# A change to a kernel

A Trainium2 kernel in Tile. Each change is traced through the code before it is run; then its result is given, and at the end why.

## The inputs

From the reference program:

~~~python
kernel_name = 'mk_conv_preact_d4_conv_nhwc96_2ac7f2'
~~~

The reference program's inputs, by name, type and shape:

~~~text
x: float32 [8, 64, 64, 96]
L0_conv_in_proj_w: float32 [384, 96]
L0_conv_conv_w: float32 [192, 1, 3, 3]
L0_conv_conv_b: float32 [192]
L0_conv_x_proj_weight: float32 [4, 38, 192]
L0_conv_dt_projs_weight: float32 [4, 192, 6]
L0_conv_dt_projs_bias: float32 [4, 192]
L0_conv_A_logs: float32 [768, 16]
L0_conv_Ds: float32 [768]
L0_conv_ln_gamma: float32 [192]
L0_conv_ln_beta: float32 [192]
L0_conv_out_proj_w: float32 [96, 192]
L1_conv_in_proj_w: float32 [384, 96]
L1_conv_conv_w: float32 [192, 1, 3, 3]
L1_conv_conv_b: float32 [192]
L1_conv_x_proj_w: float32 [4, 38, 192]
L1_conv_A_logs: float32 [4, 6]
L1_conv_Ds: float32 [4, 6, 32]
L1_conv_dt_bias: float32 [4, 6]
L1_conv_ln_w: float32 [192]
L1_conv_ln_b: float32 [192]
L1_conv_out_proj_w: float32 [96, 192]
L2_conv_in_proj_w: float32 [384, 96]
L2_conv_conv_w: float32 [192, 1, 3, 3]
L2_conv_conv_b: float32 [192]
L2_conv_x_proj_weight: float32 [4, 38, 192]
L2_conv_dt_projs_weight: float32 [4, 192, 6]
L2_conv_dt_projs_bias: float32 [4, 192]
L2_conv_A_logs: float32 [768, 16]
L2_conv_Ds: float32 [768]
L2_conv_out_norm_w: float32 [192]
L2_conv_out_norm_b: float32 [192]
L2_conv_out_proj_w: float32 [96, 192]
L3_conv_W1: float32 [384, 96]
L3_conv_b1: float32 [384]
L3_conv_W2: float32 [96, 384]
L3_conv_b2: float32 [96]
L3_conv_coef: float32 [384, 3]
~~~

## The kernel

This version passes the check below. Parts that the changes do not touch are left out, as marked.

~~~python
from contextlib import ExitStack
import numpy as np
import concourse.bass as bass
import concourse.tile as tile
from concourse import mybir
from concourse._compat import with_exitstack
F32 = mybir.dt.float32
AF = mybir.ActivationFunctionType
ALU = mybir.AluOpType
PSUM = bass.MemoryType.PSUM
DRAM = bass.MemoryType.DRAM
H = W = 64
L = H * W
DM = 96
NST = 16
RK = 6
XR = RK + 2 * NST
K = 4
LC = 512
NCH = L // LC
NCG = 6
NSG = 4
Q = 128
NQ = L // Q
HID = 384
C_IN = 0
C_XP = C_IN + 384
C_OUT = C_XP + K * 2 * XR
C_CW = C_OUT + 192
C_CB = C_CW + 18
C_D = C_CB + 2
C_G = C_D + 8
# ... lines 33 to 38 stand in the diff
K_TF = K_ID + 128
K_TB = K_TF + 128
K_UF = K_TB + 128
K_UB = K_UF + 128
# ... lines 43 to 49 stand in the diff
    tc: tile.TileContext,
    x: bass.AP,
    w0: bass.AP,
    dt0: bass.AP,
    dx0: bass.AP,
    a0: bass.AP,
    w1: bass.AP,
# ... lines 57 to 63 left out
    b3: bass.AP,
    consts: bass.AP,
    out: bass.AP,
):
    nc = tc.nc
    batch = x.shape[0]
    wp = ctx.enter_context(tc.tile_pool(name="weights", bufs=1))
    def resident(name, src, shape):
        t = wp.tile(shape, F32, name=name)
        nc.sync.dma_start(t, src)
        return t
    cst = resident("cst", consts, [128, K_ALL])
    w0s = resident("w0s", w0, [DM, C_ALL])
    a0s = resident("a0s", a0, [128, K * 24])
    w1s = resident("w1s", w1, [DM, C_ALL])
    r1s = resident("r1s", r1.partition_broadcast(128), [128, 48])
    w2s = resident("w2s", w2, [DM, C_ALL])
# ... lines 81 to 87 stand in the diff
    tris = (cst[:, K_TF : K_TF + 128], cst[:, K_TB : K_TB + 128])
    past = (cst[:, K_UF : K_UF + 128], cst[:, K_UB : K_UB + 128])
# ... lines 90 to 99 stand in the diff
        nc.scalar.activation(a, a, AF.Exp)
        nc.vector.tensor_scalar_mul(a, a, -1.0)
    def skip_sum(name, w):
        d = wp.tile([DM, 2], F32, name=name)
        nc.vector.tensor_add(d, w[:, C_D : C_D + 2], w[:, C_D + 2 : C_D + 4])
        nc.vector.tensor_add(d, d, w[:, C_D + 4 : C_D + 6])
        nc.vector.tensor_add(d, d, w[:, C_D + 6 : C_D + 8])
# ... lines 107 to 110 left out
    coef = w3bs[:, 3 * DM + 3 : 3 * DM + 12].rearrange("p (m j) -> p m j", m=3)
    lin = wp.tile([128, 3], F32, name="lin")
    nc.vector.tensor_mul(lin, coef[:, :, 2], b1)
    nc.vector.tensor_add(lin, lin, coef[:, :, 1])
    b2 = wp.tile([128, DM], F32, name="b2")
    with (
        tc.tile_pool(name="setup", bufs=2) as sp,
        tc.tile_pool(name="setup_ps", bufs=1, space=PSUM) as pp,
    ):
        wdts = []
        for i, (dtw, dtx) in enumerate(((dt0, dx0), (dt2, dx2))):
            left = sp.tile([RK, K * 192], F32, name="left")
            nc.sync.dma_start(left, dtx)
            right = sp.tile([RK, K * 192], F32, name="right")
            nc.sync.dma_start(right, dtw)
            wdt = wp.tile([DM, K, 2, 192], F32, name=f"wdt{i}")
            for k in range(K):
                pw = pp.tile([DM, 2, 192], F32, name="pw", bufs=2)
                for hf in range(2):
                    nc.tensor.matmul(
                        pw[:, hf, :],
                        left[:, k * 192 + hf * 96 : k * 192 + hf * 96 + 96],
                        right[:, k * 192 : k * 192 + 192],
                        start=True,
                        stop=True,
# ... lines 136 to 145 stand in the diff
    def group_norm(sp, pp, xs, tag):
        stats = sp.tile([DM, 8, 6], F32, name="stats")
        for j in range(8):
            nc.vector.bn_stats(stats[:, j, :], xs[:, j * 512 : (j + 1) * 512])
        mv = sp.tile([DM, 2], F32, name="mv")
        nc.vector.bn_aggr(mv, stats)
        pm = pp.tile([DM, 512], F32, name="pm", tag=tag)
        nc.tensor.matmul(pm[:, 0:1], group, mv[:, 0:1], start=True, stop=True)
        sb = sp.tile([DM, 2], F32, name="sb")
        dev = sp.tile([DM, 1], F32, name="dev")
# ... lines 156 to 159 left out
        pv = pp.tile([DM, 512], F32, name="pv", tag=tag)
        nc.tensor.matmul(pv[:, 0:1], group, dev, start=True, stop=True)
        nc.scalar.activation(dev, pv[:, 0:1], AF.Sqrt, bias=eps[:DM])
        nc.vector.reciprocal(sb[:, 0:1], dev)
        nc.vector.scalar_tensor_tensor(
            sb[:, 1:2], sb[:, 1:2], -1.0, sb[:, 0:1], ALU.mult, ALU.mult
        )
        return sb
    def load(pool, xd):
        xs = pool.tile([DM, L], F32, name="xs", bufs=1)
        for j in range(4):
            s = slice(j * 1024, (j + 1) * 1024)
            nc.sync.dma_start(xs[:, s], xd[:, s])
        return xs
    def front(sp, xd, w, u):
        with (
            tc.tile_pool(name="front", bufs=2) as fp,
            tc.tile_pool(name="front_ps", bufs=4, space=PSUM) as pp,
        ):
            xs = load(fp, xd)
            sb = group_norm(sp, pp, xs, "pf")
# ... lines 181 to 186 left out
            for j in range(8):
                xn = fp.tile([DM, 512], F32, name="xn")
                nc.gpsimd.tensor_scalar(
                    xn, xs[:, j * 512 : (j + 1) * 512], sb[:, 0:1], sb[:, 1:2], ALU.mult, ALU.add
# ... lines 191 to 213 left out
    def back(xd, w, sb, y):
        with (
            tc.tile_pool(name="back", bufs=2) as bp,
            tc.tile_pool(name="back_ps", bufs=2, space=PSUM) as pp,
        ):
            xs = load(bp, xd)
            for j in range(8):
# ... lines 221 to 228 left out
                pv = pp.tile([DM, 512], F32, name="pv")
# ... lines 230 to 271 left out
        nc.scalar.activation(v_abs, v_abs, AF.Exp, scale=-1.0)
# ... lines 273 to 277 left out
    def view(t, wh, at, n):
        if not wh:
            return t[:, at : at + n]
        return t.rearrange("p (h w) -> p w h", w=64)[:, at // 64 : (at + n) // 64, :]
    def cut(t, wh):
        return t.rearrange("p (w h) -> p w h", h=64) if wh else t
    def selective_scan(w, wdt, a, u, y):
        xproj = w[:, C_XP : C_XP + K * 2 * XR].rearrange("p (k j r) -> p k j r", k=K, j=2)
# ... lines 286 to 293 left out
        with (
            tc.tile_pool(name="dram", bufs=2, space=DRAM) as dp,
            tc.tile_pool(name="chunk", bufs=2) as cp,
            tc.tile_pool(name="soft", bufs=1) as tp,
            tc.tile_pool(name="scan", bufs=3) as gp,
            tc.tile_pool(name="state", bufs=2) as stp,
            tc.tile_pool(name="p_misc", bufs=1, space=PSUM) as pmp,
            tc.tile_pool(name="p_du", bufs=1, space=PSUM) as pup,
            tc.tile_pool(name="p_da", bufs=3, space=PSUM) as pap,
            tc.tile_pool(name="p_y", bufs=1, space=PSUM) as pyp,
            tc.manual_schedule(),
        ):
            made = {}
            def prepare(i):
                k, c = steps[i]
                wh, at = k % 2 == 1, c * LC
                uv = [view(u[:, hf, :], wh, at, LC) for hf in range(2)]
                m = made[i] = {}
                pb = pmp.tile([128, 2, LC], F32, name="pb", tag="misc")
                for hf in range(2):
                    nc.tensor.matmul(
                        pb[:32, 0, :],
                        xproj[:, k, hf, RK:XR],
                        uv[hf],
# ... lines 318 to 320 left out
                yield
                bcs = tp.tile([32, LC], F32, name="bcs")
                nc.scalar.copy(bcs, pb[:32, 0, :])
                bcd = dp.tile([32, LC], F32, name="bcd")
                nc.sync.dma_start(bcd, bcs)
                pv = pmp.tile([128, 2, LC], F32, name="pv", tag="misc")
                pv = pv[:DM]
                delta = tp.tile([DM, 2, LC], F32, name="delta")
                av = tp.tile([DM, 2, LC], F32, name="av")
                for hf in range(2):
                    for hi in range(2):
                        nc.tensor.matmul(
                            pv[:, hf, :],
                            wdt[:, k, hi, hf * 96 : hf * 96 + 96],
                            uv[hi],
# ... lines 336 to 338 left out
                    yield
                    bias = w[:, C_DTB + 2 * k + hf : C_DTB + 2 * k + hf + 1]
                    nc.scalar.activation(av[:, hf, :], pv[:, hf, :], AF.Abs, bias=bias)
                    nc.scalar.activation(delta[:, hf, :], pv[:, hf, :], AF.Relu, bias=bias)
                m["bc"] = bc = cp.tile([128, 2 * NSG, LC], F32, name="bc")
                src = bcd.rearrange("(j n) l -> n j l", n=4)
                for n in range(4):
                    nc.sync.dma_start(
                        bc[32 * n : 32 * n + 32],
                        src[n : n + 1].to_broadcast([32, 2 * NSG, LC]),
# ... lines 349 to 355 stand in the diff
                nc.scalar.activation(pv, pv, AF.Ln)
                yield
                nc.vector.tensor_sub(pv, pv, av)
                nc.vector.tensor_add(delta, delta, pv)
                dd = dp.tile([192, LC], F32, name="dd")
                m["dx"] = []
                for hf in range(2):
                    nc.sync.dma_start(dd[hf * 96 : hf * 96 + 96], delta[:, hf, :])
                    dx = cp.tile([128, 3, LC], F32, name="dx", bufs=3)
                    src = dd[hf * 96 : hf * 96 + 96].rearrange("(q c) l -> c q l", c=32)
                    for n in range(4):
                        nc.sync.dma_start(dx[32 * n : 32 * n + 32], src)
                    m["dx"].append(dx)
                m["du"] = du = tp.tile([DM, 2, LC], F32, name="du")
                for hf in range(2):
                    nc.gpsimd.tensor_mul(
                        cut(du[:, hf, :], wh), cut(delta[:, hf, :], wh), uv[hf]
                    )
                dud = dp.tile([32, 2, LC], F32, name="dud")
                nc.sync.dma_start(dud, du[64:96])
                m["du2"] = du2 = cp.tile([128, 2, LC], F32, name="du2")
                for n in range(4):
                    nc.sync.dma_start(du2[32 * n : 32 * n + 32], dud)
            def spread(t):
                m, hf = made[t // units], t % units // NSG
                m["pu"] = pu = pup.tile([128, 2, LC], F32, name="pu")
                for q in range(2):
                    rows = slice(32 * q, 32 * q + 32)
                    nc.tensor.matmul(
                        pu[:, q, :], sel[rows, :], m["du"][rows, hf, :], start=True, stop=True
                    )
            def decays(t):
                m, (k, _) = made[t // units], steps[t // units]
                hf, g = t % units // NSG, t % NSG
                m["da", t] = []
                for q in range(3):
                    da = pap.tile([128, LC], F32, name="da")
                    at = 3 * hf + q
                    nc.scalar.activation(
                        da, m["dx"][hf][:, q, :], AF.Exp, scale=av4[:, k, at, g : g + 1]
                    )
                    m["da", t].append(da)
            def with_b(t):
                m, g = made[t // units], t % NSG
                db = gp.tile([128, 2, LC], F32, name="db", bufs=2)
                nc.vector.tensor_mul(
                    db, m["pu"], m["bc"][:, g : g + 1, :].to_broadcast([128, 2, LC])
                )
                m["db", t] = db
            def with_b2(t):
                m, hf, g = made[t // units], t % units // NSG, t % NSG
                db = gp.tile([128, LC], F32, name="db2")
                nc.gpsimd.tensor_mul(db, m["du2"][:, hf, :], m["bc"][:, g, :])
                m["db2", t] = db
            def total_y(t):
                m, hf, g = made[t // units], t % units // NSG, t % NSG
                hc = m.pop(("hc", t))
                if g == 0:
                    sums.append((pyp.tile([DM, LC], F32, name="py"), hf, steps[t // units]))
                for q in range(3):
                    nc.tensor.matmul(
                        sums[-1][0][32 * q : 32 * q + 32, :],
# ... lines 418 to 422 left out
            def add_y():
                py, hf, (k, c) = sums.pop(0)
                yv = view(y[:, hf, :], k % 2 == 1, c * LC, LC)
                nc.vector.tensor_add(yv, yv, cut(py, k % 2 == 1))
            parts = {}
            for i in range(len(steps)):
                for n in range(8):
                    parts.setdefault(units * (i - 1) - 3 + n, []).append(i)
            going = {}
            def prepare_parts(t):
                for i in parts.get(t, ()):
                    if i not in going:
                        going[i] = prepare(i)
                    next(going[i], None)
# ... lines 437 to 439 left out
            decays(0)
# ... lines 441 to 443 left out
            state = None
            sums = []
            for t in range(total):
# ... lines 447 to 452 left out
                last = 0 if rev else LC - 1
                way = slice(None, None, -1) if rev else slice(None)
                if j == 0:
                    before, state = state, stp.tile([128, 3 * units], F32, name="state")
                if t + 1 < total:
                    decays(t + 1)
# ... lines 459 to 461 left out
                h = gp.tile([128, 3, LC], F32, name="h", bufs=2)
                das, db, db2 = m.pop(("da", t)), m.pop(("db", t)), m.pop(("db2", t))
                for q in range(3):
                    at = 3 * j + q
                    init = 0.0 if first else before[:, at : at + 1]
                    nc.vector.tensor_tensor_scan(
                        h[:, q, way],
                        das[q][:, way],
                        db2[:, way] if q == 2 else db[:, q, way],
                        init,
                        ALU.mult,
                        ALU.add,
                    )
                nc.scalar.copy(state[:, 3 * j : 3 * j + 3], h[:, :, last])
                if t > NSG and g == 1:
                    add_y()
                hc = gp.tile([128, 3, LC], F32, name="hc", bufs=2)
                nc.gpsimd.tensor_mul(
                    hc, h, m["bc"][:, NSG + g : NSG + g + 1, :].to_broadcast([128, 3, LC])
# ... lines 481 to 483 left out
                if t > 0:
                    total_y(t - 1)
                m["hc", t] = hc
                prepare_parts(t)
            total_y(total - 1)
            add_y()
# ... lines 490 to 513 stand in the diff
                            uv = [u[:, hf, c * Q : (c + 1) * Q] for hf in range(2)]
                        else:
                            uc = cp.tile([DM, 2, Q], F32, name="uc")
                            for hf in range(2):
                                nc.gpsimd.tensor_copy(
                                    cut(uc[:, hf, :], True), view(u[:, hf, :], True, c * Q, Q)
                                )
                            uv = [uc[:, hf, :] for hf in range(2)]
                        pt = ptp.tile([128, 192], F32, name="pt")
                        for hf in range(2):
                            nc.tensor.transpose(
                                pt[:, hf * 96 : hf * 96 + 96], uv[hf], ident[:DM, :DM]
                            )
                        nc.scalar.copy(xt[:, c, :], pt)
                        if c % 4 == 0:
                            px = pxp.tile([128, 4, 2, XR], F32, name="px")
                        for hf in range(2):
                            nc.tensor.matmul(
                                px[:, c % 4, :, :],
                                uv[hf],
                                xproj[:, o::2, hf, :],
                                start=(hf == 0),
                                stop=(hf == 1),
# ... lines 537 to 542 stand in the diff
                        nc.vector.tensor_add(
                            t1[:, :, i, :],
                            xd[:, :, i, 0:RK],
                            bias.unsqueeze(1).to_broadcast([128, NQ, RK]),
                        )
                    nc.scalar.activation(dt, t1, AF.Relu)
                    nc.scalar.activation(t1, t1, AF.Abs)
                    softplus(t1, dt, t2)
# ... lines 551 to 667 stand in the diff
            sb = front(lp, xd, w, u)
            y = lp.tile([DM, 2, L], F32, name="y")
            for hf in range(2):
                nc.gpsimd.tensor_scalar_mul(y[:, hf, :], u[:, hf, :], d[:, hf : hf + 1])
            scan(u, y)
            back(xd, w, sb, y)
    def spectral_layer(xd, dst):
        with tc.tile_pool(name="spec", bufs=1) as lp, tc.tile_pool(name="spec2", bufs=2) as sp:
            xs = load(lp, xd)
            xn = lp.tile([DM, L], F32, name="xn")
            xt = lp.tile([64, 64, DM], F32, name="xt", tag="turn")
            x1 = lp.tile([64, 128, DM], F32, name="x1")
            g = lp.tile([128, 128, DM], F32, name="g")
            with tc.tile_pool(name="ps0", bufs=4, space=PSUM) as pp:
                sb = group_norm(lp, pp, xs, "t")
                for j in range(8):
                    s = slice(j * 512, (j + 1) * 512)
                    nc.gpsimd.tensor_scalar(
                        xn[:, s], xs[:, s], sb[:, 0:1], sb[:, 1:2], ALU.mult, ALU.add
                    )
                for h0 in range(0, 64, 4):
                    pt = pp.tile([64, 4, DM], F32, name="pt", tag="t")
                    for i in range(4):
                        nc.tensor.transpose(
                            pt[:, i, :], xn[:, (h0 + i) * 64 : (h0 + i) * 64 + 64], ident[:DM, :DM]
                        )
                    nc.vector.tensor_copy(xt[:, h0 : h0 + 4, :], pt)
                for c0 in range(0, DM, 4):
                    pt = pp.tile([64, 4, 128], F32, name="pt", tag="t")
                    for i in range(4):
                        nc.tensor.matmul(pt[:, i, :], xt[:, :, c0 + i], up, start=True, stop=True)
                    dv = x1[:, :, c0 : c0 + 4].rearrange("p w c -> p c w")
                    if c0 % 8:
                        nc.scalar.copy(dv, pt)
                    else:
                        nc.vector.tensor_copy(dv, pt)
            with (
                tc.tile_pool(name="ps1", bufs=2, space=PSUM) as pp,
                tc.tile_pool(name="ps3", bufs=3, space=PSUM) as ph,
            ):
                for w0_ in range(0, 128, 4):
# ... lines 709 to 711 left out
                    x2 = sp.tile([DM, 4 * 128], F32, name="x2")
                    nc.scalar.copy(x2, p2.rearrange("p a b -> p (a b)"))
                    f = sp.tile([128, 3, 4 * 128], F32, name="f")
                    for m in range(3):
# ... lines 716 to 719 left out
                        nc.scalar.activation(
# ... lines 721 to 723 left out
                            scale=coef[:, m, 2:3],
                            bias=lin[:, m : m + 1],
# ... lines 726 to 742 left out
            with tc.tile_pool(name="ps2", bufs=3, space=PSUM) as pp:
# ... lines 744 to 753 left out
                for h0 in range(0, 64, 4):
# ... lines 755 to 757 left out
                    for i in range(4):
                        nc.tensor.transpose(
                            p7[:, i, :], xs[:, (h0 + i) * 64 : (h0 + i) * 64 + 64], ident[:DM, :DM]
                        )
                    res = sp.tile([64, 4, DM], F32, name="res")
                    nc.scalar.copy(res, p7)
                    nc.vector.tensor_add(res, res, p6)
                    nc.sync.dma_start(dst[:, h0 : h0 + 4, :], res)
    with tc.For_i(0, batch, 1) as b:
        xd = xp.tile([DM, L], F32, name="xd")
        with (
            tc.tile_pool(name="load", bufs=1) as lp,
            tc.tile_pool(name="load_ps", bufs=2, space=PSUM) as pp,
        ):
# ... lines 772 to 777 left out
            for j in range(8):
                pt = pp.tile([DM, 4, 128], F32, name="pt")
                for i in range(4):
                    nc.tensor.transpose(pt[:, i, :], tok[:, 4 * j + i, :], ident)
                xs = lp.tile([DM, 512], F32, name="xs", bufs=2)
                nc.vector.tensor_copy(xs, pt.rearrange("p a b -> p (a b)"))
                nc.sync.dma_start(xd[:, j * 512 : (j + 1) * 512], xs)
        mamba_layer(xd, w0s, dsum[0], lambda u, y: selective_scan(w0s, wdts[0], a0s, u, y))
        mamba_layer(xd, w1s, dsum[1], lambda u, y: chunked_scan(w1s, u, y))
        mamba_layer(xd, w2s, dsum[2], lambda u, y: selective_scan(w2s, wdts[1], a2s, u, y))
        dst = out[bass.ds(b, 1)].rearrange("b h w c -> (b h) w c").rearrange("h w c -> w h c")
        spectral_layer(xd, dst)
def _constants():
    c = np.zeros((128, K_ALL), np.float64)
    m = np.arange(128)
    r, s = m[:, None], m[None, :]
    c[:DM, K_SEL : K_SEL + 128] = r[:DM] % 32 == s % 32
    c[:, K_RED : K_RED + 32] = r % 32 == s[:, :32]
    c[:, K_ID : K_ID + 128] = r == s
    c[:, K_TF : K_TF + 128] = r <= s
# ... lines 798 to 803 stand in the diff
    keep_dn = np.where(f < 32, 1.0, np.where(f == 32, 0.5, 0.0))
    wave = np.cos(2 * np.pi * (m[:, None, None] * (m[None, :, None] - m[None, None, :]) % 128) / 128)
    low_up = np.einsum("k,kij->ij", keep_up, wave) / 128
    low_dn = np.einsum("k,kij->ij", keep_dn, wave) / 128
    c[:64, K_UP : K_UP + 128] = 2 * low_up[:, ::2].T
    c[:, K_DN : K_DN + 64] = low_dn[::2, :].T
    return c.astype(np.float32)
def _halves(v):
    v = np.asarray(v)
    lead = v.shape[:-1]
    v = v.reshape(*lead, 2, DM)
    return np.moveaxis(v, -1, 0).reshape(DM, -1)
def _pack(in_proj, conv_w, conv_b, x_proj, ds, gamma, beta, out_proj, dt_bias=None):
    xproj = np.asarray(x_proj).reshape(K, XR, 2, DM).transpose(3, 0, 2, 1).reshape(DM, -1)
    conv = np.asarray(conv_w).reshape(2, DM, 9).transpose(1, 0, 2).reshape(DM, -1)
    parts = [
        np.asarray(in_proj).T,
        xproj,
        np.asarray(out_proj).reshape(DM, 2, DM).transpose(2, 1, 0).reshape(DM, -1),
        conv,
        _halves(conv_b),
        _halves(np.asarray(ds).reshape(K, 192)),
        _halves(gamma),
        _halves(beta),
        np.zeros((DM, 8), np.float32) if dt_bias is None else _halves(dt_bias),
    ]
    return np.ascontiguousarray(np.concatenate(parts, axis=1))
def _arrays(inputs):
    i = {k: np.asarray(v) for k, v in inputs.items()}
    def selective(p, gamma, beta):
# ... lines 834 to 844 left out
        dtw = np.ascontiguousarray(i[p + "dt_projs_weight"].transpose(2, 0, 1).reshape(RK, K * 192))
        dtx = np.ascontiguousarray(
            i[p + "x_proj_weight"][:, :RK].transpose(1, 0, 2).reshape(RK, K * 192)
# ... lines 848 to 890 left out
def kernel(**inputs):
# ... lines 892 to 895 left out
    for name, a in _arrays(inputs).items():
        a = np.ascontiguousarray(a)
        arrays[f"in_{name}_dram"] = a
        args.append(
            nc.dram_tensor(
# ... lines 901 to 904 left out
    args.append(nc.dram_tensor("out_0_dram", shape, F32, kind="ExternalOutput").ap())
# ... lines 906 to 909 left out
~~~

## The check

Each version is built for the chip and then run in the instruction-level simulator with its race detector on. The run must end, and the outputs must be finite and agree with the reference within bounds. A version can fail by a data race, a semaphore race, a deadlock, NaN or inf, wrong values, a read of memory that it has not written, or a refusal by the build. The simulator fills memory that was never written with NaN and refuses most reads of bytes that still belong to an earlier tile. Tile gives a tile its slot at its first write; tiles of one tag take their slots in the order in which the code first writes them, while other ready work may be reordered; a deadlock over slots is found when the kernel is built.

## Change 1, to the kernel above

~~~diff
--- before.py
+++ after.py
@@ -33,6 +33,7 @@
 C_B = C_G + 2
 C_DTB = C_B + 2
 C_ALL = C_DTB + 8
+LWC = 6 * RK + 2
 K_SEL = 0
 K_RED = K_SEL + 128
 K_ID = K_RED + 32
@@ -43,7 +44,11 @@
 K_GRP = K_UB + 128
 K_UP = K_GRP + 96
 K_DN = K_UP + 128
-K_ALL = K_DN + 64
+K_LW = K_DN + 64
+K_DIA = K_LW + 2 * LWC
+K_S6 = K_DIA + 6
+K_BLK = K_S6 + 96
+K_ALL = K_BLK + 192
 @with_exitstack
 def tile_vision_stack(
     ctx: ExitStack,
@@ -81,7 +86,6 @@
     a2s = resident("a2s", a2, [128, K * 24])
     w3as = resident("w3as", w3a, [DM, HID])
     w3bs = resident("w3bs", w3b, [128, 3 * DM + 12])
-    b3s = resident("b3s", b3.partition_broadcast(128), [128, DM])
     sel = cst[:DM, K_SEL:K_RED]
     red = cst[:, K_RED:K_ID]
     ident = cst[:, K_ID : K_ID + 128]
@@ -90,10 +94,14 @@
     group = cst[:DM, K_GRP : K_GRP + 96]
     up = cst[:64, K_UP : K_UP + 128]
     down = cst[:, K_DN : K_DN + 64]
+    lw_fixed = cst[:, K_LW : K_LW + 2 * LWC].rearrange("p (i r) -> p i r", i=2)
+    heads = cst[:, K_DIA : K_DIA + RK]
+    sel6 = cst[:, K_S6 : K_S6 + 96]
+    block = cst[:DM, K_BLK : K_BLK + 192]
     eps = wp.tile([128, 1], F32, name="eps")
     nc.vector.memset(eps, 1e-5)
-    ones = wp.tile([128, 128], F32, name="ones")
-    nc.vector.memset(ones, 1.0)
+    one = wp.tile([128, 1], F32, name="one")
+    nc.vector.memset(one, 1.0)
     avg = wp.tile([DM, DM], F32, name="avg")
     nc.vector.memset(avg, 1.0 / 192)
     for a in (a0s, a2s, r1s[:, 24:48]):
@@ -136,10 +144,12 @@
                     )
                 nc.vector.tensor_copy(wdt[:, k, :, :], pw)
             wdts.append(wdt)
+        b3s = sp.tile([128, DM], F32, name="b3s")
+        nc.sync.dma_start(b3s, b3.partition_broadcast(128))
         pb = pp.tile([128, DM], F32, name="pb")
         for m in range(3):
             c0 = sp.tile([128, 128], F32, name="c0")
-            nc.vector.tensor_scalar_mul(c0, ones, coef[:, m, 0:1])
+            nc.vector.tensor_copy(c0, coef[:, m, 0:1].to_broadcast([128, 128]))
             nc.tensor.matmul(pb, c0, w2t[:, m, :], start=(m == 0), stop=(m == 2))
         nc.vector.tensor_add(b2, pb, b3s)
     xp = ctx.enter_context(tc.tile_pool(name="residual", bufs=1, space=DRAM))
@@ -349,7 +359,7 @@
                     )
                 yield
                 nc.scalar.activation(av, av, AF.Exp, scale=-1.0)
-                nc.scalar.activation(pv, av, AF.Identity, bias=ones[:DM, 0:1])
+                nc.scalar.activation(pv, av, AF.Identity, bias=one[:DM])
                 yield
                 nc.vector.scalar_tensor_tensor(av, pv, -1.0, av, ALU.add, ALU.subtract)
                 yield
@@ -490,24 +500,29 @@
     def chunked_scan(w, u, y):
         xproj = w[:, C_XP : C_XP + K * 2 * XR].rearrange("p (k j r) -> p k j r", k=K, j=2)
         for o in range(2):
-            with (
-                tc.tile_pool(name="order", bufs=1) as op,
-                tc.tile_pool(name="chunk1", bufs=2) as cp,
-                tc.tile_pool(name="state1", bufs=3) as stp,
-            ):
+            with tc.tile_pool(name="order", bufs=1) as op:
                 xt = op.tile([128, NQ, 192], F32, name="xt")
                 xd = op.tile([128, NQ, 2, XR], F32, name="xd")
                 dt = op.tile([128, NQ, 2, RK], F32, name="dt")
-                dt_a = op.tile([128, NQ, 2, RK], F32, name="dt_a")
-                e_cum = op.tile([128, NQ, 2, RK], F32, name="e_cum")
+                lw = op.tile([128, 2, NQ, LWC], F32, name="lw")
                 d_end = op.tile([128, NQ, 2, RK], F32, name="d_end")
-                e_all = op.tile([128, NQ, 2, RK], F32, name="e_all")
-                t1 = op.tile([128, NQ, 2, RK], F32, name="t1")
-                t2 = op.tile([128, NQ, 2, RK], F32, name="t2")
+                crw = op.tile([DM, 2, 2, RK, NST], F32, name="crw")
+                for i in range(2):
+                    nc.gpsimd.tensor_copy(
+                        lw[:, i, :, :], lw_fixed[:, i : i + 1, :].to_broadcast([128, NQ, LWC])
+                    )
+                    for hf in range(2):
+                        nc.gpsimd.tensor_copy(
+                            crw[:, i, hf, :, :],
+                            xproj[:, o + 2 * i, hf, RK + NST : XR]
+                            .unsqueeze(1)
+                            .to_broadcast([DM, RK, NST]),
+                        )
                 with (
+                    tc.tile_pool(name="turn", bufs=2) as cp,
                     tc.tile_pool(name="pt", bufs=2, space=PSUM) as ptp,
                     tc.tile_pool(name="px", bufs=2, space=PSUM) as pxp,
-                    tc.tile_pool(name="pc", bufs=1, space=PSUM) as pcp,
+                    tc.tile_pool(name="pc", bufs=2, space=PSUM) as pcp,
                 ):
                     for c in range(NQ):
                         if o == 0:
@@ -537,6 +552,8 @@
                             )
                         if c % 4 == 3:
                             nc.vector.tensor_copy(xd[:, c - 3 : c + 1, :, :], px)
+                    t1 = cp.tile([128, NQ, 2, RK], F32, name="t1", bufs=1)
+                    t2 = cp.tile([128, NQ, 2, RK], F32, name="t2", bufs=1)
                     for i in range(2):
                         k = o + 2 * i
                         bias = r1s[:, k * RK : (k + 1) * RK]
@@ -551,117 +568,226 @@
                     for i in range(2):
                         k = o + 2 * i
                         a = r1s[:, 24 + k * RK : 24 + (k + 1) * RK]
+                        dt_a = lw[:, i, :, RK : 2 * RK]
                         nc.vector.tensor_mul(
-                            dt_a[:, :, i, :],
-                            dt[:, :, i, :],
-                            a.unsqueeze(1).to_broadcast([128, NQ, RK]),
+                            dt_a, dt[:, :, i, :], a.unsqueeze(1).to_broadcast([128, NQ, RK])
                         )
-                        pc = pcp.tile([128, NQ, RK], F32, name="pc", bufs=2)
-                        nc.tensor.matmul(pc, tris[i], dt_a[:, :, i, :], start=True, stop=True)
-                        nc.scalar.activation(e_cum[:, :, i, :], pc, AF.Exp)
-                        pe = pcp.tile([128, NQ, RK], F32, name="pe", bufs=2)
-                        nc.tensor.matmul(pe, past[i], dt_a[:, :, i, :], start=True, stop=True)
+                        pe = pcp.tile([128, NQ, RK], F32, name="pe")
+                        nc.tensor.matmul(pe, past[i], dt_a, start=True, stop=True)
                         nc.scalar.activation(d_end[:, :, i, :], pe, AF.Exp)
                     nc.vector.tensor_mul(d_end, d_end, dt)
-                    pa = pcp.tile([128, NQ, 2, RK], F32, name="pa", tag="pc", bufs=2)
-                    nc.tensor.matmul(pa, ones, dt_a, start=True, stop=True)
-                    nc.scalar.activation(e_all, pa, AF.Exp)
                 with (
-                    tc.tile_pool(name="p_bc", bufs=1, space=PSUM) as pbp,
-                    tc.tile_pool(name="p_cb", bufs=1, space=PSUM) as pcb,
+                    tc.tile_pool(name="quad", bufs=3) as qp,
+                    tc.tile_pool(name="chunk1", bufs=2) as cp,
+                    tc.tile_pool(name="state1", bufs=2) as stp,
+                    tc.tile_pool(name="p_quad", bufs=2, space=PSUM) as pqp,
                     tc.tile_pool(name="p_seg", bufs=2, space=PSUM) as psg,
-                    tc.tile_pool(name="p_yc", bufs=1, space=PSUM) as pyc,
+                    tc.tile_pool(name="p_y", bufs=1, space=PSUM) as pyp,
                     tc.tile_pool(name="p_st", bufs=1, space=PSUM) as pst,
+                    tc.manual_schedule(),
                 ):
-                    for i in range(2):
+                    quads = {}
+                    def quad(i, base):
                         k = o + 2 * i
-                        state = None
-                        order = range(NQ) if i == 0 else range(NQ - 1, -1, -1)
-                        for n, c in enumerate(order):
-                            if n % 4 == 0:
-                                base = c - c % 4
-                                uv = [
-                                    view(u[:, hf, :], o == 1, base * Q, 4 * Q) for hf in range(2)
-                                ]
-                                bc = cp.tile([NST, 2, 4 * Q], F32, name="bc")
-                                for m in range(2):
-                                    pb = pbp.tile([NST, 4 * Q], F32, name="pb")
-                                    at = RK + NST * m
-                                    for hf in range(2):
-                                        nc.tensor.matmul(
-                                            pb,
-                                            xproj[:, k, hf, at : at + NST],
-                                            uv[hf],
-                                            start=(hf == 0),
-                                            stop=(hf == 1),
-                                        )
-                                    nc.scalar.copy(bc[:, m, :], pb)
-                            here = slice((c % 4) * Q, (c % 4) * Q + Q)
-                            cb = pcb.tile([128, Q], F32, name="cb")
+                        m = quads[i, base] = {}
+                        uv = [view(u[:, hf, :], o == 1, base * Q, 4 * Q) for hf in range(2)]
+                        pb = pqp.tile([128, 4 * Q], F32, name="pb", tag="quad")
+                        for hf in range(2):
                             nc.tensor.matmul(
-                                cb, bc[:, 0, here], bc[:, 1, here], start=True, stop=True
+                                pb[:NST],
+                                xproj[:, k, hf, RK : RK + NST],
+                                uv[hf],
+                                start=(hf == 0),
+                                stop=(hf == 1),
                             )
-                            cbm = cp.tile([128, Q], F32, name="cbm")
-                            nc.vector.tensor_mul(cbm, cb, tris[i])
-                            r = cp.tile([128, RK, Q], F32, name="r")
+                        bt = cp.tile([NST, 4 * Q], F32, name="bt")
+                        nc.scalar.copy(bt, pb[:NST])
+                        yield
+                        pr = pqp.tile([128, 4 * Q], F32, name="pr", tag="quad")
+                        for hf in range(2):
+                            nc.tensor.matmul(
+                                pr[:DM],
+                                crw[:, i, hf, :, :].rearrange("p h n -> p (h n)"),
+                                uv[hf],
+                                start=(hf == 0),
+                                stop=(hf == 1),
+                            )
+                        cr = cp.tile([DM, 4 * Q], F32, name="cr")
+                        nc.scalar.copy(cr, pr[:DM])
+                        yield
+                        pl = pqp.tile([128, 2, 256], F32, name="pl", tag="quad")
+                        for j in range(4):
+                            for part, at in ((0, RK), (1, 0)):
+                                nc.tensor.matmul(
+                                    pl[32 * j : 32 * j + 32, part, :Q],
+                                    lw[:, i, base + j, at : at + 32],
+                                    tris[i],
+                                    start=True,
+                                    stop=True,
+                                )
+                        m["lr"] = lr = qp.tile([128, 2, Q], F32, name="lr")
+                        nc.scalar.copy(lr, pl[:, :, :Q])
+                        yield
+                        m["rr"] = rr = qp.tile([128, RK, Q], F32, name="rr")
+                        nc.gpsimd.tensor_mul(
+                            rr,
+                            lr[:, 1:2, :].to_broadcast([128, RK, Q]),
+                            heads.unsqueeze(2).to_broadcast([128, RK, Q]),
+                        )
+                        cb = pqp.tile([128, 4, Q], F32, name="cb", tag="quad")
+                        for j in range(4):
+                            here = slice(j * Q, j * Q + Q)
+                            nc.tensor.matmul(
+                                cb[:, j, :], bt[:, here], cr[:NST, here], start=True, stop=True
+                            )
+                        m["cbm"] = cbm = qp.tile([128, 4, Q], F32, name="cbm")
+                        nc.vector.tensor_mul(
+                            cbm, cb, tris[i].unsqueeze(1).to_broadcast([128, 4, Q])
+                        )
+                        yield
+                        pd = pqp.tile([128, 4, Q], F32, name="pd", tag="quad")
+                        for j in range(4):
+                            rows = slice(32 * j, 32 * j + 32)
+                            nc.tensor.matmul(
+                                pd[:DM, j, :], sel6[rows, :], lr[rows, 0, :], start=True, stop=True
+                            )
+                        m["ec"] = ec = qp.tile([DM, 4, Q], F32, name="ec")
+                        nc.scalar.activation(ec, pd[:DM], AF.Exp)
+                        yield
+                        m["ce"] = ce = qp.tile([DM, 4, Q], F32, name="ce")
+                        nc.gpsimd.tensor_mul(ce, ec, cr.rearrange("p (j t) -> p j t", j=4))
+                    items = []
+                    for n in range(NQ):
+                        items += [(0, n), (1, NQ - 1 - n)]
+                    states = [None, None]
+                    live = {}
+                    def by_head(v, n):
+                        return v.unsqueeze(2).to_broadcast([128, RK, n])
+                    def sums(n):
+                        for e in (n, n + 1):
+                            i, c = items[e]
+                            live[e] = it = {"sg": psg.tile([128, 2, 4, Q], F32, name="sg")}
+                            if e + 2 < len(items):
+                                it["bw"] = bw = cp.tile([128, RK, NST], F32, name="bw", bufs=4)
+                                nc.gpsimd.tensor_mul(
+                                    bw,
+                                    xd[:, c, i, RK : RK + NST]
+                                    .unsqueeze(1)
+                                    .to_broadcast([128, RK, NST]),
+                                    by_head(d_end[:, c, i, :], NST),
+                                )
+                        for p in range(2):
+                            for e in (n, n + 1):
+                                i, c = items[e]
+                                m, j = quads[i, c - c % 4], c % 4
+                                rows = slice(32 * j, 32 * j + 32)
+                                nc.tensor.matmul(
+                                    live[e]["sg"][:, p, :3, :],
+                                    m["lr"][rows, 0, :],
+                                    m["rr"][rows, 3 * p : 3 * p + 3, :],
+                                    start=True,
+                                    stop=True,
+                                )
+                    def decays(n):
+                        st = pst.tile([DM, 2, 192], F32, name="st")
+                        for e in (n, n + 1):
+                            i, c = items[e]
+                            it = live[e]
+                            it["wt"] = wt = cp.tile([128, RK, Q], F32, name="wt", bufs=4)
+                            sg = it.pop("sg")[:, :, :3, :]
+                            nc.scalar.activation(sg, sg, AF.Abs)
+                            nc.scalar.activation(
+                                wt.rearrange("p (a h) t -> p a h t", a=2), sg, AF.Exp, scale=-1.0
+                            )
+                            it["xdt"] = xdt = cp.tile([128, RK, 32], F32, name="xdt", bufs=4)
                             nc.gpsimd.tensor_mul(
-                                r,
-                                tris[i].unsqueeze(1).to_broadcast([128, RK, Q]),
-                                dt_a[:, c, i, :].unsqueeze(2).to_broadcast([128, RK, Q]),
+                                xdt,
+                                xt[:, c, :].rearrange("p (h d) -> p h d", h=RK),
+                                by_head(dt[:, c, i, :], 32),
                             )
-                            wt = cp.tile([128, RK, Q], F32, name="wt")
-                            for p in range(2):
-                                hs = slice(3 * p, 3 * p + 3)
-                                sg = psg.tile([128, 3, Q], F32, name="sg")
-                                nc.tensor.matmul(sg, past[i], r[:, hs, :], start=True, stop=True)
-                                nc.scalar.activation(wt[:, hs, :], sg, AF.Exp)
+                            if "bw" in it:
+                                it["st"] = st[:, i, :]
+                                nc.tensor.matmul(
+                                    st[:, i, :],
+                                    it["bw"].rearrange("p h n -> p (h n)"),
+                                    xt[:, c, :],
+                                    start=True,
+                                    stop=True,
+                                )
+                    def weights(n):
+                        for e in (n, n + 1):
+                            i, c = items[e]
+                            m, j, it = quads[i, c - c % 4], c % 4, live[e]
                             nc.vector.tensor_mul(
-                                wt, wt, cbm.unsqueeze(1).to_broadcast([128, RK, Q])
+                                it["wt"],
+                                it["wt"],
+                                m["cbm"][:, j : j + 1, :].to_broadcast([128, RK, Q]),
                             )
-                            xc = xt[:, c, :].rearrange("p (h d) -> p h d", h=RK)
-                            def by_head(v, rows=128):
-                                return v.unsqueeze(2).to_broadcast([rows, RK, 32])
-                            xdt = cp.tile([128, RK, 32], F32, name="xdt")
-                            nc.gpsimd.tensor_mul(xdt, xc, by_head(dt[:, c, i, :]))
-                            yp = pyc.tile([128, RK, 32], F32, name="yp")
-                            for hd in range(RK):
-                                nc.tensor.matmul(
-                                    yp[:, hd, :], wt[:, hd, :], xdt[:, hd, :], start=True, stop=True
-                                )
-                            yc = cp.tile([128, RK, 32], F32, name="yc")
-                            if state is None:
-                                nc.vector.tensor_copy(yc, yp)
-                            else:
-                                yi = pyc.tile([128, RK, 32], F32, name="yi")
-                                nc.tensor.matmul(
-                                    yi, bc[:, 1, here], state, start=True, stop=True
-                                )
-                                nc.vector.tensor_mul(yc, yi, by_head(e_cum[:, c, i, :]))
-                                nc.vector.tensor_add(yc, yc, yp)
-                            if n + 1 < NQ:
-                                xde = cp.tile([128, RK, 32], F32, name="xde")
-                                nc.gpsimd.tensor_mul(xde, xc, by_head(d_end[:, c, i, :]))
-                                sp = pst.tile([NST, RK, 32], F32, name="sp")
-                                nc.tensor.matmul(
-                                    sp, xd[:, c, i, RK : RK + NST], xde, start=True, stop=True
-                                )
-                                before, state = state, stp.tile([NST, RK, 32], F32, name="state")
-                                if before is None:
-                                    nc.vector.tensor_copy(state, sp)
-                                else:
-                                    nc.vector.tensor_mul(
-                                        state, before, by_head(e_all[:NST, c, i, :], NST)
+                            it["before"] = states[i]
+                            if "st" in it:
+                                own = stp.tile([DM, 192], F32, name=f"own{i}")
+                                nc.vector.tensor_mul(own, it["st"], block)
+                                if states[i] is not None:
+                                    last = Q - 1 if i == 0 else 0
+                                    new = stp.tile([DM, 192], F32, name=f"state{i}")
+                                    nc.vector.scalar_tensor_tensor(
+                                        new,
+                                        states[i],
+                                        m["ec"][:, j, last : last + 1],
+                                        own,
+                                        ALU.mult,
+                                        ALU.add,
                                     )
-                                    nc.vector.tensor_add(state, state, sp)
-                            yt = pyc.tile([DM, 2, Q], F32, name="yt")
-                            ycf = yc.rearrange("p h d -> p (h d)")
+                                    own = new
+                                states[i] = own
+                    def outputs(n):
+                        py = pyp.tile([DM, 2, 2, Q], F32, name="py")
+                        for e in (n, n + 1):
+                            i, c = items[e]
+                            m, j, it = quads[i, c - c % 4], c % 4, live[e]
+                            it["py"] = py[:, i, :, :]
                             for hf in range(2):
-                                nc.tensor.transpose(
-                                    yt[:, hf, :], ycf[:, hf * 96 : hf * 96 + 96], ident
-                                )
+                                for q in range(3):
+                                    h = 3 * hf + q
+                                    nc.tensor.matmul(
+                                        py[32 * q : 32 * q + 32, i, hf, :],
+                                        it["xdt"][:, h, :],
+                                        it["wt"][:, h, :],
+                                        start=True,
+                                        stop=it["before"] is None,
+                                    )
+                                if it["before"] is not None:
+                                    nc.tensor.matmul(
+                                        py[:, i, hf, :],
+                                        it["before"][:, 96 * hf : 96 * hf + 96],
+                                        m["ce"][:, j, :],
+                                        start=False,
+                                        stop=True,
+                                    )
+                    def add_y(n):
+                        for e in (n, n + 1):
+                            i, c = items[e]
+                            py = live.pop(e)["py"]
                             for hf in range(2):
                                 yv = view(y[:, hf, :], o == 1, c * Q, Q)
-                                nc.vector.tensor_add(yv, yv, cut(yt[:, hf, :], o == 1))
+                                nc.vector.tensor_add(yv, yv, cut(py[:, hf, :], o == 1))
+                    parts = {}
+                    for p in range(NQ // 4):
+                        for i, base in ((0, 4 * p), (1, NQ - 4 - 4 * p)):
+                            for n in range(6):
+                                parts.setdefault(4 * p - 5 + i + n // 2, []).append((i, base))
+                    going = {}
+                    for n in range(-5, NQ + 1):
+                        for f, at in ((add_y, n - 1), (decays, n + 1), (weights, n + 1)):
+                            if 0 <= at < NQ:
+                                f(2 * at)
+                        for key in parts.get(n, ()):
+                            if key not in going:
+                                going[key] = quad(*key)
+                            next(going[key], None)
+                        for f, at in ((outputs, n), (sums, n + 2)):
+                            if 0 <= at < NQ:
+                                f(2 * at)
     def mamba_layer(xd, w, d, scan):
         with tc.tile_pool(name="layer", bufs=1) as lp:
             u = lp.tile([DM, 2, L], F32, name="u")
@@ -798,6 +924,13 @@
     c[:, K_TB : K_TB + 128] = r >= s
     c[:, K_UF : K_UF + 128] = r > s
     c[:, K_UB : K_UB + 128] = r < s
+    for i, edge in enumerate((0, 127)):
+        c[edge, K_LW + i * LWC : K_LW + i * LWC + RK] = -1
+        c[edge, K_LW + i * LWC + 2 * RK : K_LW + i * LWC + 3 * RK] = 1
+    h = np.arange(RK)
+    c[:, K_DIA : K_DIA + RK] = (m[:, None] % 32 < 2 * RK) & (m[:, None] % 32 % RK == h)
+    c[:, K_S6 : K_S6 + 96] = r % 32 == s[:, :96] // NST
+    c[:DM, K_BLK : K_BLK + 192] = r[:DM] // NST == np.arange(192)[None, :] // 32
     c[:DM, K_GRP : K_GRP + 96] = (r[:DM] // 3 == s[:, :DM] // 3) / 3.0
     f = np.minimum(m, 128 - m)
     keep_up = np.where(f <= 32, 1.0, 0.0)
~~~

### Trace

1. Hunks in order.
- Constants: `LWC` = 38; `K_LW`, `K_DIA`, `K_S6`, `K_BLK` are appended and `K_ALL` grows.
- Resident tiles: `b3s` moves to the setup pool, and `ones` [128,128] becomes `one` [128,1].
- Setup: `c0` becomes a broadcast copy.
- softplus bias: `one[:DM]`.
- `chunked_scan`, first half: new `lw` and `crw`; `e_cum`, `e_all` and the `pa` matmul go.
- `chunked_scan`, second half: a pipeline under `tc.manual_schedule()` with pools `quad` (bufs 3), `chunk1`, `state1` and four PSUM pools.
- `_constants`: fills the new columns.

2. `b3s` and `c0`. The DMA fills `b3s` before `tensor_add(b2, pb, b3s)`. `coef[:, m, 0:1].to_broadcast([128, 128])` gives the same values as ones times coef. `one` is memset before use. Unprinted lines might still name `ones`; nothing printed does.

3. `lw` contents. Columns 0..5 hold -1 in the edge row, 6..11 hold dt_a, 12..17 hold +1 in the edge row, and the rest are zero. GpSimd writes all 38 columns, then VectorE writes 6..11. Slices 6..37 and 0..31 are each 32 wide and in bounds. Row 0 of `tris[0]` and row 127 of `tris[1]` are all ones. So `lr` part 0 has rows cum (0..5) and 1 (6..11); part 1 has rows -1 (0..5) and cum (6..11). Rows 12..17 of part 1 are masked by `heads`. The product is cum(t) - cum(s), as before. `Abs` then `Exp` with scale -1 keeps the unused triangle finite, and `cbm` zeroes it. The values are right.

4. State algebra. `st` is B·d_end against x, masked by `block` to its head. `ec` at `last` = 127 or 0 is the full decay. `ce` = exp(cum)·C per (head, n), so the K=96 matmul gives the inter-chunk term. This closes.

5. `py` accumulation. It is [96,2,2,128] F32 = 2048 bytes, one bank. For each (i, hf) three `start=True` writes cover quadrants 0..2, then, where `it["before"]` is not None, one `start=False` write follows before the next start. The Trainium skill's PSUM page says that a start clears bits over bank × quadrants; no open group is cut, because each closes before the next begins.

6. PSUM banks, second half: `quad` 2×1, `sg` (4096 bytes) 2×2, `py` 1, `st` (1536 bytes) 1, total 8. First half: 2+2+2 = 6. Both fit.

7. Does `pd` collide? Four K=32 matmuls at rows 0, 32, 64, 96 write one bank: `pd[:DM, j, :]`. The Trainium skill's PSUM page says that different row tiles may not access one bank at the same time, and no wait is written between them. This is a real hazard on silicon; whether this check sees it is not settled by the code. It stays open as a possible B.

8. Timetable of `quad`. Its segments 0..5 are bt, cr, lr, rr+cbm, ec, ce. Segment s of (i, p) runs at loop n = `4 * p - 5 + i + s // 2`.
- (0,0): cbm at n=-4.
- (1,28): cbm at n=-3.
- (0,4): cbm at n=0.
- (1,24): cbm at n=1.
Consumers: `weights(a)` at n=a-1, `outputs(a)` at n=a, `sums(a)` at n=a-2. Pair 0 uses its quads from n=-2, after they are made. No quad is read before it exists.

9. Are three slots enough for `lr`? The fourth `lr`, (1,24), is written at n=1 and needs the slot of (0,0). Pair 3, `items[6] = (0, 3)`, reads that `lr` in `sums(6)` at n=1, after the parts. So the writer stands earlier in the code than the last reader of the old tile. The writer is ScalarE and the reader is TensorE. Is that already fatal? In the passing selective scan `decays(t + 1)` writes three `da` tiles into `bufs=3` before the scan of t reads the old three; there too ScalarE waits for a later-written instruction of another engine. So such an inversion is possible across engines if their queues do not form a cycle.

10. Cycle test for `lr`. At n=1 TensorE has `st` for pair 2, pd (0,4), pl and cb of (1,24), outputs of pair 1, then sums of pair 3. cb takes the slot of that pd, freed by the `ec` activation, which precedes the fourth `lr` on ScalarE. The `sg` slots are freed by `decays` of pair 2, earlier at n=1. TensorE therefore reaches `sums(6)`, and `lr` is released. `rr` (GpSimd writer, TensorE reader) closes likewise. No cycle here.

11. The same test for `cbm`. Write: `nc.vector.tensor_mul(cbm, cb, ...)`, fourth tile at n=1. The tiles live then are (0,0), (1,28) and (0,4): three of three. The oldest, (0,0), has its last read in `weights(6)`, `m["cbm"][:, j : j + 1, :]` with i=0, c=3, j=3. That call runs at n=2 through `(weights, n + 1)`. Its reader is `nc.vector.tensor_mul(it["wt"], ...)`, again VectorE. So a VectorE write at n=1 needs a slot that only a VectorE read at n=2 releases.

12. Can another slot free it? (1,28) serves c = 31..28, pairs 0..3, so it too is read at n=2. (0,4) serves pairs 4..7. No slot frees before n=2. With `tc.manual_schedule()` holding each engine to the written order, VectorE waits on its own later instruction.

13. Could the scheduler hoist `weights(6)`? It depends on `decays(6)` and `sums(6)`, neither of which needs the new `cbm`, so free reordering would escape. The pool, however, is opened under `manual_schedule`, whose point is the written order; the `da` case needs only cross-engine slack, not reordering within one engine.

14. `ec` and `ce`. The fourth `ec` is at n=2 on ScalarE, after `weights(6)` of n=2 in the code; it closes. The fourth `ce` is at n=2 on GpSimd, while its old slot is read by `outputs(6)` at n=3 on TensorE; this crosses engines only and resembles `lr`.

15. Later quads repeat step 11: (1, 28-4p) makes cbm at n=4p-3, while the pair 4p-1 weights run at n=4p-2. The first occurrence is p=1.

16. Ranking: the `cbm` slot cycle on VectorE is met when the kernel is built, before any run; the `pd` row-tile conflict could only appear at run time. The forecast is a deadlock over the three `cbm` slots, with the remaining doubt on whether manual scheduling may still move `weights` ahead.

Verdict before the run: it deadlocks (chance of passing: 30 in 100).

### Result

The version deadlocked.

~~~text
DeadlockException: Deadlock detected!
Tile cbm_8501 (needed by I-8502, InstTensorTensor from kernel.py::644) is waiting for a slot of tag 'cbm' (without tag= or offset=, a tile's tag is its name) of pool 'quad' (bufs=3); all of that tag's slots are held by cbm_8272, cbm_8311, cbm_8412.
Tile py_8566 (needed by I-8567, InstMatmult from kernel.py::752) is waiting for a slot of tag 'py' (without tag= or offset=, a tile's tag is its name) of pool 'p_y' (bufs=1); all of that tag's slots are held by py_8503.
Tile ec_8562 (needed by I-8563, InstActivation from kernel.py::655) is waiting for a slot of tag 'ec' (without tag= or offset=, a tile's tag is its name) of pool 'quad' (bufs=3); all of that tag's slots are held by ec_8289, ec_8318, ec_8479.
If the tiles on a line above must be live at the same time, raise bufs= for their tag or give some of them another tag.
  line 1039, in kernel: with tile.TileContext(nc) as tc:
~~~

## Trying a fix

Step 11 found this fault: `cbm_8501` is the fourth cbm, and 8272, 8311, 8412 hold its three slots until `weights(6)`, later on VectorE. The py and ec waits follow. Step 14's fourth `ce` also cycles, through `bw` and `st`. Both writes must come later.

~~~diff
--- before.py
+++ after.py
@@ -635,4 +635,14 @@
                             heads.unsqueeze(2).to_broadcast([128, RK, Q]),
                         )
+                        yield
+                        pd = pqp.tile([128, 4, Q], F32, name="pd", tag="quad")
+                        for j in range(4):
+                            rows = slice(32 * j, 32 * j + 32)
+                            nc.tensor.matmul(
+                                pd[:DM, j, :], sel6[rows, :], lr[rows, 0, :], start=True, stop=True
+                            )
+                        m["ec"] = ec = qp.tile([DM, 4, Q], F32, name="ec")
+                        nc.scalar.activation(ec, pd[:DM], AF.Exp)
+                        yield
                         cb = pqp.tile([128, 4, Q], F32, name="cb", tag="quad")
                         for j in range(4):
@@ -645,13 +655,4 @@
                             cbm, cb, tris[i].unsqueeze(1).to_broadcast([128, 4, Q])
                         )
-                        yield
-                        pd = pqp.tile([128, 4, Q], F32, name="pd", tag="quad")
-                        for j in range(4):
-                            rows = slice(32 * j, 32 * j + 32)
-                            nc.tensor.matmul(
-                                pd[:DM, j, :], sel6[rows, :], lr[rows, 0, :], start=True, stop=True
-                            )
-                        m["ec"] = ec = qp.tile([DM, 4, Q], F32, name="ec")
-                        nc.scalar.activation(ec, pd[:DM], AF.Exp)
                         yield
                         m["ce"] = ce = qp.tile([DM, 4, Q], F32, name="ce")
@@ -775,5 +776,5 @@
                     for p in range(NQ // 4):
                         for i, base in ((0, 4 * p), (1, NQ - 4 - 4 * p)):
-                            for n in range(6):
+                            for n in range(7):
                                 parts.setdefault(4 * p - 5 + i + n // 2, []).append((i, base))
                     going = {}
~~~

The fourth cbm moves to n=2, after `weights(6)`, and the fourth ce to n=3, after the `bw` of `sums(8)`. Their consumers stand at n=3 and n=4, so nothing is late. No tile grows, which matters because SBUF looks nearly full. Risks are another cross-engine cycle through the two quad PSUM slots or the two state slots, and a fault at run time that the deadlock hid; neither shows in a recount. Chance of passing: 77 in 100.

The patched version failed with a data race.

~~~text
PsumBankConflict: PSUM bank conflict (core 0): PE WRITE(pd_8277) and the earlier PE WRITE(pd_8277) both use PSUM bank 1, partitions 0-31, and nothing orders them: the earlier instruction is PE instruction #1386 and engine PE is only synchronized with PE instructions through #1383. PSUM collision: two Tensor Engine matmuls from different row tiles (stationary operands at SBUF partitions 0 and 32, tiling mode 32x128) write the same PSUM bank quadrant (partitions 0-95 and 0-95) without ordering. The PE array runs different row tiles of one tiling mode concurrently; on trn2 this is NRT error 1004 (PSUM_COLLISION) at 4 or more fp32 columns per matmul and silently wrong sums at 1-2 columns. Order the two with a semaphore wait, or put them on different banks. (neuron-cc's scheduler fences such pairs, in a pass concourse does not run; Tile serializes the accesses to each PSUM bank.)
[cut]
~~~

### A second try, on top of the first

The cbm deadlock is gone and the build ends; the run shows a fault it hid, the one step 7 left open. The message is cut, but names `pd_8277` twice: writes from rows 0 and 32, both to partitions 0-95 of bank 1. Those are the matmuls of `sel6[rows, :]` with `lr[rows, 0, :]`: `rows` moves by 32 with j, and `pd`, 4*128 fp32 values or 2048 bytes, is one bank. Queue order does not keep different row tiles apart there. The change brought that loop in. The repair must use one row tile per bank. Each result is the running sum of dt_a, repeated over 16 n per head, so dt_a repeated over n, times `tris[i]` with K=128, gives it directly. The printed `sg` and `pu` matmuls give each bank one row tile; `cb` stays on row 0.

~~~diff
--- before.py
+++ after.py
@@ -47,6 +47,5 @@
 K_LW = K_DN + 64
 K_DIA = K_LW + 2 * LWC
-K_S6 = K_DIA + 6
-K_BLK = K_S6 + 96
+K_BLK = K_DIA + 6
 K_ALL = K_BLK + 192
 @with_exitstack
@@ -97,5 +96,4 @@
     lw_fixed = cst[:, K_LW : K_LW + 2 * LWC].rearrange("p (i r) -> p i r", i=2)
     heads = cst[:, K_DIA : K_DIA + RK]
-    sel6 = cst[:, K_S6 : K_S6 + 96]
     block = cst[:DM, K_BLK : K_BLK + 192]
     eps = wp.tile([128, 1], F32, name="eps")
@@ -636,9 +634,20 @@
                         )
                         yield
+                        dn = cp.tile([128, 4, RK, NST], F32, name="dn", bufs=1)
+                        for j in range(4):
+                            nc.gpsimd.tensor_copy(
+                                dn[:, j, :, :],
+                                lw[:, i, base + j, RK : 2 * RK]
+                                .unsqueeze(2)
+                                .to_broadcast([128, RK, NST]),
+                            )
                         pd = pqp.tile([128, 4, Q], F32, name="pd", tag="quad")
                         for j in range(4):
-                            rows = slice(32 * j, 32 * j + 32)
                             nc.tensor.matmul(
-                                pd[:DM, j, :], sel6[rows, :], lr[rows, 0, :], start=True, stop=True
+                                pd[:DM, j, :],
+                                dn[:, j, :, :].rearrange("p h n -> p (h n)"),
+                                tris[i],
+                                start=True,
+                                stop=True,
                             )
                         m["ec"] = ec = qp.tile([DM, 4, Q], F32, name="ec")
@@ -931,5 +940,4 @@
     h = np.arange(RK)
     c[:, K_DIA : K_DIA + RK] = (m[:, None] % 32 < 2 * RK) & (m[:, None] % 32 % RK == h)
-    c[:, K_S6 : K_S6 + 96] = r % 32 == s[:, :96] // NST
     c[:DM, K_BLK : K_BLK + 192] = r[:DM] // NST == np.arange(192)[None, :] // 32
     c[:DM, K_GRP : K_GRP + 96] = (r[:DM] // 3 == s[:, :DM] // 3) / 3.0
~~~

All four writes to `pd` now use the full 128 rows, so no two row tiles meet in its bank, and the sums are the same. The new tile `dn` takes 1536 bytes per partition in a nearly full SBUF; dropping `sel6` returns 384. Its GpSimd copies come before any wait on a later `pd` or output, so no cycle is seen. Left are the SBUF total and a further fault or wrong value at run time. Chance of passing: 78 in 100.

The patched version passed the check.

The run confirms that both faults are gone for the check; the patched version was not run on a chip. It cures them: cbm and ce are written later, and `pd` contracts over 128 rows. No run tested the ce move alone. It gives up lead time, and `dn` has one slot. The first try says that all three `cbm` slots are held until `weights(6)`; that holds for the tiles of (0,0) and (1,28), while the tile of (0,4) is read up to pair 7. "Both writes must come later" is too strong: by the same count a fourth slot for each tag would serve, if SBUF holds it. So is "must use one row tile per bank": the message also offers a semaphore wait.

## Why change 1 failed

Under `tc.manual_schedule()` an engine does not pass its own waiting write, so if every slot of the tag has its last reader later on that engine, none is ever freed. The message bears out the slots; the written order rests on that call. Before the change no manual schedule held this scan, and each chunk used its `cbm` at once. The second rule: different row tiles of one tiling mode that write the same PSUM bank quadrant need order. Formerly `pc` contracted over 128 rows.

On a chip. The build stops while the instructions are being ordered, so no program exists and nothing reaches a chip.

The trace in hindsight. The forecast was right. Steps 11 and 12 decided it. Step 14 is false in "this crosses engines only and resembles `lr`". The fourth `ce` holds up GpSimd, which later makes the `bw` of `sums(8)`; TensorE needs that in `decays(8)` before `outputs(6)`. With three slots and the old timetable `ce` would close a cycle too (not run). Step 13 rested on a guess about manual scheduling, which the message settles. Step 7's doubt about `pd` was settled by the first try's run: the check does see it.

To carry over. When a software pipeline is placed under manual scheduling, compare for each tag the place in the written order of each write from number bufs+1 on with the last reads of the tiles that then hold its slots. If all of these reads are later, follow the writer's engine onward to see whether each of them, or anything it needs, stands behind the write. Then look at each PSUM bank for matmuls whose operands start at different rows with no wait between them, since a build that stops hides them.
